# A change to a kernel

A Trainium2 kernel in Tile for eight cores. Each change is traced through the code before it is run; then its result is given, and at the end why.

## The inputs

From the reference program:

~~~python
kernel_name = 'mk_macaron_d1_jaxref_r8_b28879'
_drawn_inputs = setup_float32
def setup_float32(seed: int=0):
    np.random.seed(seed)
    _w = jnp.asarray
    def _L0_attn_setup():
        import jax, jax.numpy as jnp
        import numpy as np
        D_MODEL = 256
        D_HEAD = 128
        N_HEADS = 16
        D_LATENT = 64
        B = 2
        S = 256
        key = jax.random.key(0)
        ks = jax.random.split(key, 6)
        sc = 0.02
        return {'x': jax.random.normal(ks[0], (B, S, D_MODEL), jnp.float32), 'W_down': jax.random.normal(ks[1], (D_LATENT, D_MODEL), jnp.float32) * sc, 'W_uk': jax.random.normal(ks[2], (N_HEADS * D_HEAD, D_LATENT), jnp.float32) * sc, 'W_uv': jax.random.normal(ks[3], (N_HEADS * D_HEAD, D_LATENT), jnp.float32) * sc, 'W_q': jax.random.normal(ks[4], (N_HEADS * D_HEAD, D_MODEL), jnp.float32) * sc, 'W_o': jax.random.normal(ks[5], (D_MODEL, N_HEADS * D_HEAD), jnp.float32) * sc}
    _L0_attn_in = _L0_attn_setup()
    def _L0_ffn_setup():
        import jax, jax.numpy as jnp
        import numpy as np
        import math
        NUM_EXPERTS = 12
        TOP_K = 2
        CAP_FACTOR = 1.25
        key = jax.random.key(0)
        k0, k1, k2, k3, k4 = jax.random.split(key, 5)
        B, S, H, F = (4, 512, 256, 32)
        hidden_states = jax.random.normal(k0, (B, S, H), jnp.float32)
        gate_w = jax.random.normal(k1, (NUM_EXPERTS, H), jnp.float32) * 0.02
        w1 = jax.random.normal(k2, (NUM_EXPERTS, F, H), jnp.float32) * 0.02
        w2 = jax.random.normal(k3, (NUM_EXPERTS, H, F), jnp.float32) * 0.02
        w3 = jax.random.normal(k4, (NUM_EXPERTS, F, H), jnp.float32) * 0.02
        return dict(hidden_states=hidden_states, gate_w=gate_w, w1=w1, w2=w2, w3=w3)
    _L0_ffn_in = _L0_ffn_setup()
    _d = {'L0_attn_x': _L0_attn_in['x'], 'L0_attn_W_down': _L0_attn_in['W_down'], 'L0_attn_W_uk': _L0_attn_in['W_uk'], 'L0_attn_W_uv': _L0_attn_in['W_uv'], 'L0_attn_W_q': _L0_attn_in['W_q'], 'L0_attn_W_o': _L0_attn_in['W_o'], 'L0_ffn_gate_w': _L0_ffn_in['gate_w'], 'L0_ffn_w1': _L0_ffn_in['w1'], 'L0_ffn_w2': _L0_ffn_in['w2'], 'L0_ffn_w3': _L0_ffn_in['w3']}
    _x0 = _d['L0_attn_x']
    _d['L0_attn_x'] = jax.random.normal(jax.random.fold_in(jax.random.key(0), 1), (2, 512, 256), dtype=_x0.dtype)
    del _x0
    return _d
def setup_float32(seed=0):
    import zlib
    import numpy as np
    out = dict(_drawn_inputs(seed))
    spreads = {}
    factors = {'L0_attn_W_down': 7.206,
     'L0_attn_W_uk': 8.0,
     'L0_attn_W_uv': 6.324,
     'L0_attn_W_q': 8.0,
     'L0_attn_W_o': 6.436,
     'L0_ffn_gate_w': 8.0,
     'L0_ffn_w1': 8.0,
     'L0_ffn_w2': 8.0,
     'L0_ffn_w3': 8.0}
    for name, (base, spread) in spreads.items():
        noise = np.random.default_rng([zlib.crc32(name.encode()), seed]).standard_normal(out[name].shape)
        drawn = base * np.exp(spread * noise) if base else spread * noise
        out[name] = jnp.asarray(drawn.astype(out[name].dtype))
    for name, factor in factors.items():
        out[name] = (out[name] * factor).astype(out[name].dtype)
    return out
def setup_inputs():
    return {k: jnp.asarray(v).astype(jnp.bfloat16) for k, v in setup_float32(0).items()}
~~~

## The kernel

This version passes the check below. Lines that stand in the diff are not repeated here, as marked.

~~~python
from concourse import mybir
import concourse.bass as bass
F32 = mybir.dt.float32
F16 = mybir.dt.float16
BF = mybir.dt.bfloat16
U32 = mybir.dt.uint32
ALU = mybir.AluOpType
ACT = mybir.ActivationFunctionType
AX = mybir.AxisListType
MESH = ("core_a", "core_b", "hbm")
NEG = -1.0e30
CAP = 107.0
SHIFT = 16.0
GROUPS = [[0, 1, 2], [3, 4, 5], [6, 7]]
def input_shard_spec():
    return {
        "L0_attn_x": ("core_a", None, None),
        "L0_attn_W_q": (MESH, None),
        "L0_attn_W_uk": (MESH, None),
        "L0_attn_W_uv": (MESH, None),
        "L0_attn_W_o": (None, MESH),
    }
def kernel(tc, ins, outs):
    nc = tc.nc
    out = outs[0]
    V, S, G, T, SP = nc.vector, nc.scalar, nc.gpsimd, nc.tensor, nc.sync
    with tc.sbuf_pool(name="sb", bufs=1) as sb, tc.psum_pool(name="ps", bufs=1) as ps, tc.manual_schedule():
        def big(name):
            return ps.tile([128, 2, 512], F32, name=name, tag="big", bufs=2)
        def small(shape, dt, name):
            return ps.tile(shape, dt, name=name, tag="small", bufs=4)
# ... lines 32 to 46 stand in the diff
            out=w1n[:],
            in_=ins["L0_ffn_w1"][:, :, :].rearrange("e f d -> (e f) d").rearrange("(c p) d -> p c d", p=128),
        )
        SP.dma_start(
            out=w3n[:],
            in_=ins["L0_ffn_w3"][:, :, :].rearrange("e f d -> (e f) d").rearrange("(c p) d -> p c d", p=128),
# ... lines 53 to 59 stand in the diff
        SP.dma_start(out=wq[:], in_=ins["L0_attn_W_q"][:, :].rearrange("(h p) d -> p h d", p=128))
        wuk = st([128, 2, 64], BF, "wuk")
        SP.dma_start(out=wuk[:], in_=ins["L0_attn_W_uk"][:, :].rearrange("(h p) l -> p h l", p=128))
        won = st([128, 2, 256], BF, "won")
        SP.dma_start(out=won[:], in_=ins["L0_attn_W_o"][:, :].rearrange("(c p) d -> p c d", p=128))
        wuv = st([128, 2, 64], BF, "wuv")
        SP.dma_start(out=wuv[:], in_=ins["L0_attn_W_uv"][:, :].rearrange("(h p) l -> p h l", p=128))
        def ones_tile(shape, name, dt=BF, val=1.0, eng=V):
            t = st(shape, dt, name)
            eng.memset(t[:], val)
            return t
        def asel(t, pattern, op, fill, base, cm):
            G.affine_select(out=t, in_=t, pattern=pattern, compare_op=op, fill=fill, base=base, channel_multiplier=cm)
        idb = ones_tile([128, 128], "idb", val=0.0)
        tri = ones_tile([128, 128], "tri")
        ones128 = ones_tile([128, 128], "ones128")
        asel(idb[:], [[-1, 128]], ALU.not_equal, 1.0, 0, 1)
        one1 = ones_tile([128, 1], "one1", F32)
        pid_v = V.partition_id()
        j_v = pid_v % 4
        b4_v = nc.s_assert_within(pid_v - j_v, 0, 4, skip_runtime_bounds_check_because="pid is below 8")
        junk = st([128, 1], F32, "junk")
        S.activation(out=junk[:], in_=one1[:], func=ACT.Silu)
        colk = st([32, 32], F32, "colk")
        keyrow = st([1, 32], F32, "keyrow")
        for t in (keyrow, colk):
            G.iota(t[:], pattern=[[16, 2], [1, 4], [4, 4]], base=0, channel_multiplier=0, allow_small_or_imprecise_dtypes=True)
        iot = st([128, 2, 12], F32, "iot")
        G.iota(iot[:], pattern=[[0, 2], [1, 12]], base=0, channel_multiplier=0, allow_small_or_imprecise_dtypes=True)
        asel(tri[:], [[1, 128]], ALU.is_gt, 0.0, 0, -1)
        asel(tri[:], [[-32, 4], [0, 32]], ALU.is_ge, 0.0, 0, 1)
        selx = st([128, 32], BF, "selx")
        V.tensor_copy(out=selx[:], in_=idb[:, bass.ds(j_v * 32, 32)])
        epst = ones_tile([128, 3, 9], "epst", F32, 0.0)
        V.memset(epst[:, :, 8:9], 256e-5)
        nhalf = ones_tile([128, 1], "nhalf", F32, -0.5)
        mms = [ones_tile([128, 36], "mm%d" % i, val=0.0) for i in range(2)]
        idh = st([128, 128], F16, "idh")
        V.tensor_copy(out=idh[:], in_=idb[:])
        sel = st([24, 384], F16, "sel")
        V.tensor_tensor(
            out=sel[:].rearrange("s (e f) -> s e f", f=32),
            in0=idb[0:24, 0:12].unsqueeze(2).to_broadcast([24, 12, 32]),
            in1=idb[0:24, 12:24].unsqueeze(2).to_broadcast([24, 12, 32]),
            op=ALU.add,
        )
        sgn = ones_tile([128, 2], "sgn", F32, 0.25)
        V.memset(sgn[:, 1:2], -0.25)
        half2 = ones_tile([128, 2], "half2", F32, 0.25)
        with tc.collective(
            replica_groups=[list(range(8))],
            shared_outs=[A_all[:], M_all[:], lat_all[:], cnt1_all[:], cnt3_all[:]] + [t[:] for t in y_alls],
            sems=9,
        ) as cc:
            sA, sM, sL, s1, s3 = cc.sems[:5]
            sY = cc.sems[5:]
            def gather(dst, src, sem, pat, sizes=None):
                inc = cc.remote_dma_broadcast_einops(dst, src, remote_sem=sem, repeat=pat, sizes=sizes)
                cc.wait_inc(sem, inc, acquire=[dst])
            def fill(n, w=128):
                f = big("fill")
                for i in range(n):
# ... lines 122 to 129 stand in the diff
                G.tensor_tensor(out=rstd[:], in0=mv[:, 1:2], in1=nhalf[:], op=ALU.pow)
                return mv, rstd
            def normalize(xin, mv, rstd, name):
                xn = st([128, 256], F16, name + "xn")
                V.tensor_scalar(out=xn[:], in0=xin, scalar1=mv[:, 0:1], scalar2=rstd[:], op0=ALU.subtract, op1=ALU.mult)
                return xn
            def transposed(xn, name):
                xnT = st([128, 2, 128], F16, name + "xnT")
                tp = small([128, 2, 128], F16, name + "tp")
                for c in range(2):
# ... lines 140 to 155 stand in the diff
                V.tensor_sub(out=d[:], in0=top[:, 0:1], in1=top[:, 1:2])
                return m, d
            def count(mm, n):
                cps = small([4, 36], F32, n + "cps")
                T.matmul(cps[:], lhsT=blk[:], rhs=mm[:], start=True, stop=True)
                return cps
            def send_counts(cps, cnt_all, sem, n):
                cmy = st([4, 36], BF, n + "cmy")
                V.tensor_copy(out=cmy[:], in_=cps[:])
                gather(cnt_all[:], cmy[:], sem, "R q f -> S (R q) f")
            def weigh(m, d, rstd, n):
                hr = st([128, 1], F32, n + "hr")
                V.tensor_scalar(out=hr[:], in0=rstd[:], scalar1=0.5, scalar2=None, op0=ALU.mult)
                th = st([128, 1], F32, n + "th")
                S.activation(out=th[:], in_=d[:], func=ACT.Tanh, scale=hr[:])
                rw = st([128, 2], F32, n + "rw")
                V.scalar_tensor_tensor(out=rw[:], in0=sgn[:], scalar=th[:], in1=half2[:], op0=ALU.mult, op1=ALU.add)
                mrw = st([128, 2, 12], F16, n + "mrw")
                V.tensor_tensor(out=mrw[:], in0=m, in1=rw[:].unsqueeze(2).to_broadcast([128, 2, 12]), op=ALU.mult)
                return mrw
            def weights_T(mrw, n):
                mps = small([24, 128], F16, n + "mps")
                transp(mps[:], mrw[:].rearrange("p k e -> p (k e)"), idh[:])
                mT = st([24, 128], F16, n + "mT")
                S.copy(out=mT[:], in_=mps[:])
                return mT
            def kept(cnt_all, mm, mT, n):
                pos = small([24, 128], F32, n + "pos")
                T.matmul(pos[:], lhsT=mm[:, 12:36], rhs=tri[:], start=True, stop=False)
                T.matmul(pos[:], lhsT=cnt_all[:, 12:36], rhs=pre[:].rearrange("q k i -> q (k i)"), start=False, stop=False)
                T.matmul(pos[:], lhsT=cnt_all[:, 0:24], rhs=ones128[0:32, :], start=False, stop=True)
                cT = st([24, 128], F16, n + "cT")
                V.scalar_tensor_tensor(out=cT[:], in0=pos[:], scalar=CAP, in1=mT[:], op0=ALU.is_lt, op1=ALU.mult)
                return cT
            def hidden_mm(xnT, n, k):
                hp = small([128, 2, 128], F32, n + "hp")
                for m in range(2):
                    for c in range(2):
                        T.matmul(hp[:, m, :], lhsT=w13T[:, m, c, k * 128 : k * 128 + 128], rhs=xnT[:, c, :], start=(c == 0), stop=(c == 1))
                return hp
            def hidden_p(hp, n, k):
                h1 = st([128, 128], F32, n + "h1_%d" % k)
                S.copy(out=h1[:], in_=hp[:, 0, :])
                p = st([128, 128], F32, n + "p_%d" % k)
                V.tensor_tensor(out=p[:], in0=hp[:, 1, :], in1=h1[:], op=ALU.mult)
                return p
            def hidden_u(p, n, k):
                u = st([128, 128], F16, n + "u_%d" % k)
                S.activation(out=u[:], in_=p[:], func=ACT.Silu)
                return u
            def combine(us, cT, yp, n):
                ces = []
                for k in range(3):
# ... lines 209 to 223 stand in the diff
                for k in range(4):
                    T.matmul(
                        xtp[:, c, 32 * k : 32 * k + 32],
                        lhsT=xb[:, k, c * 128 : c * 128 + 128],
                        rhs=selx[:],
                        start=True,
# ... lines 230 to 250 stand in the diff
                wps = wpsb[:, m, 0:384].bitcast(BF).rearrange("p (c f) -> p c f", c=2)
                for c in range(2):
                    for k in range(3):
# ... lines 254 to 305 stand in the diff
                for h in range(2):
                    T.matmul(Aps[:, c, h, :], lhsT=wq[:, h, c * 128 : c * 128 + 128], rhs=wuk[:, h, :], start=True, stop=True)
            S.activation(out=A_my[:], in_=Aps[:], func=ACT.Copy, scale=128.0**-0.5)
            gather(A_all[:], A_my[:].rearrange("p c h l -> p (c h l)"), sA, "R p f -> S p R f")
            wdT = st([128, 2, 128], BF, "wdT")
# ... lines 311 to 346 stand in the diff
                T.matmul(lps[:], lhsT=wdT[:, c, :], rhs=xnT2[:, c, :], start=(c == 0), stop=(c == 1))
            lat_my = st([128, 128], F16, "lat_my")
            V.tensor_copy(out=lat_my[:], in_=lps[:])
            gather(lat_all[:], lat_my[:], sL, "R p f -> S p R f")
            qT = st([128, 8, 128], F16, "qT")
            for g in range(2):
                qps = small([128, 4, 128], F32, "qps")
                for r in range(4):
                    for c in range(2):
                        T.matmul(
                            qps[:, r, :],
                            lhsT=A_all[:, g * 4 + r, c * 128 : c * 128 + 128],
                            rhs=xnT2[:, c, :],
                            start=(c == 0),
                            stop=(c == 1),
# ... lines 362 to 390 stand in the diff
            scores(*steps[0])
            scores(*steps[1])
            lvp = small([128, 4, 64], F16, "lvp")
            for k in range(4):
                transp(lvp[:, k, :], lat[0:64, k].rearrange("p j i -> p (j i)"), idh[0:64, 0:64])
            V.tensor_copy(out=latv[:, :, 0:64], in_=lvp[:])
            def project(g):
                pairs = GROUPS[g]
                tpc = small([128, len(pairs), 128], F16, "tpc")
                for r in range(len(pairs)):
                    transp(tpc[:, r, :], cns[g][:, 2 * r : 2 * r + 2, :].rearrange("p h l -> p (h l)"), idh[:])
# ... lines 402 to 467 stand in the diff
                gather(y_alls[k][:], y[32 * k : 32 * k + 32, :], sY[k], "R (h s) f -> S (R h) s f", dict(h=4, s=8))
        outv = out[:, :, :].rearrange("b (k m s) d -> k b m (s d)", k=4, s=8)
        for k in range(4):
            (SP, S, G, SP)[k].dma_start(
                out=outv[k], in_=y_alls[k][:].rearrange("p s d -> p (s d)")
            )
~~~

## The check

Each version is built for the chip and then run in the instruction-level simulator with its race detector on. The run must end, and the outputs must be finite and agree with the reference within bounds. A version can fail by a data race, a semaphore race, a deadlock, NaN or inf, wrong values, a read of memory that it has not written, or a refusal by the build. The simulator fills memory that was never written with NaN and refuses most reads of bytes that still belong to an earlier tile. Tile gives a tile its slot at its first write; tiles of one tag take their slots in the order in which the code first writes them, while other ready work may be reordered; a deadlock over slots is found when the kernel is built.

## Change 1, to the kernel above

~~~diff
--- before.py
+++ after.py
@@ -32,15 +32,15 @@
         def st(shape, dt, name):
             return sb.tile(shape, dt, name=name)
         A_all = st([128, 8, 256], F16, "A_all")
-        M_all = st([128, 8, 256], F16, "M_all")
+        M_all = st([128, 8, 268], F16, "M_all")
         lat_all = st([128, 8, 128], F16, "lat_all")
         cnt1_all = st([32, 36], BF, "cnt1_all")
         cnt3_all = st([32, 36], BF, "cnt3_all")
         y_alls = [st([32, 8, 256], BF, "y_all%d" % k) for k in range(4)]
         xb = st([128, 4, 256], BF, "xb")
-        SP.dma_start(out=xb[:], in_=ins["L0_attn_x"][0, :, :].rearrange("(k p) d -> p k d", p=128))
+        S.dma_start(out=xb[:], in_=ins["L0_attn_x"][0, :, :].rearrange("(k p) d -> p k d", p=128))
         gw = st([12, 256], BF, "gw")
-        S.dma_start(out=gw[:], in_=ins["L0_ffn_gate_w"][:, :])
+        SP.dma_start(out=gw[:], in_=ins["L0_ffn_gate_w"][:, :])
         w1n = st([128, 3, 256], BF, "w1n")
         w3n = st([128, 3, 256], BF, "w3n")
         S.dma_start(
@@ -53,7 +53,7 @@
         )
         w2n = st([128, 2, 12, 32], BF, "w2n")
         for t in range(2):
-            SP.dma_start(out=w2n[:, t], in_=ins["L0_ffn_w2"][:, :, :].rearrange("e (p t) f -> t p e f", t=2)[t])
+            SP.dma_start(out=w2n[:, t], in_=ins["L0_ffn_w2"][:, :, :].rearrange("e (t p) f -> t p e f", t=2)[t])
         wdn = st([64, 256], BF, "wdn")
         SP.dma_start(out=wdn[:], in_=ins["L0_attn_W_down"][:, :])
         wq = st([128, 2, 256], BF, "wq")
@@ -122,8 +122,9 @@
                     T.matmul(f[:, 0, 0:w], lhsT=ones128[:], rhs=ones128[:, 0:w], start=True, stop=True)
             def transp(dst_ps, src, ident):
                 T.transpose(dst_ps, src, ident)
-            def stats(xin, i, name):
+            def stats_a(xin, i):
                 V.bn_stats(out=epst[:, i, 0:6], in_=xin)
+            def stats_b(i, name):
                 mv = st([128, 2], F32, name + "mv")
                 V.bn_aggr(out=mv[:], in_=epst[:, i, :])
                 rstd = st([128, 1], F32, name + "rstd")
@@ -140,16 +141,13 @@
                     transp(tp[:, c, :], xn[:, c * 128 : c * 128 + 128], idh[:])
                 V.tensor_copy(out=xnT[:], in_=tp[:])
                 return xnT
-            def top2(xT_, gT_, mv, mm, n):
-                lgp = small([128, 12], F32, n + "lgp")
-                for c in range(2):
-                    T.matmul(lgp[:], lhsT=xT_[:, c, :], rhs=gT_[:, c, :], start=(c == 0), stop=(c == 1))
-                lg = st([128, 12], F32, n + "lg")
-                V.scalar_tensor_tensor(out=lg[:], in0=nGs[:], scalar=mv[:, 0:1], in1=lgp[:], op0=ALU.mult, op1=ALU.add)
+            def top2(lg, mm, n, between=lambda i: None):
                 top = st([128, 8], F32, n + "top")
-                V.max(out=top[:], in_=lg[:])
+                V.max(out=top[:], in_=lg)
+                between(0)
                 idx = st([128, 8], U32, n + "idx")
-                V.max_index(out=idx[:], in_max=top[:], in_values=lg[:])
+                V.max_index(out=idx[:], in_max=top[:], in_values=lg)
+                between(1)
                 m = mm[:, 12:36].rearrange("p (k e) -> p k e", k=2)
                 V.tensor_tensor(out=m, in0=iot[:], in1=idx[:, 0:2].unsqueeze(2).to_broadcast([128, 2, 12]), op=ALU.is_equal)
                 d = st([128, 1], F32, n + "d")
@@ -209,15 +207,40 @@
                     ce = small([128, 128], F32, n + "ce")
                     T.matmul(ce[:], lhsT=sel[:, k * 128 : k * 128 + 128], rhs=cT[:], start=True, stop=True)
                     ces.append(ce)
-                for k in range(3):
-                    hs = st([128, 128], F16, n + "hs_%d" % k)
+                hss = [st([128, 128], F16, n + "hs_%d" % k) for k in range(3)]
+                for k, hs in enumerate(hss):
                     V.tensor_tensor(out=hs[:], in0=ces[k][:], in1=us[k][:], op=ALU.mult)
-                    T.matmul(yp[:], lhsT=hs[:], rhs=w2T[:, k, :], start=False, stop=(k == 2), skip_group_check=True)
+                    T.matmul(yp, lhsT=hs[:], rhs=w2T[:, k, :], start=False, stop=(k == 2), skip_group_check=True)
+                return hss
             blkf = st([128, 4], F32, "blkf")
             V.tensor_reduce(out=blkf[:], in_=idb[:].rearrange("p (q i) -> p q i", i=32), axis=AX.X, op=ALU.add)
             blk = st([128, 4], BF, "blk")
             V.tensor_copy(out=blk[:], in_=blkf[:])
-            fill(18)
+            fill(14)
+            gT = st([128, 2, 12], BF, "gT")
+            gps = small([128, 2, 16], BF, "gps")
+            for c in range(2):
+                transp(gps[:, c, 0:12], gw[:, c * 128 : c * 128 + 128], idb[0:12, 0:12])
+            V.tensor_copy(out=gT[:], in_=gps[:, :, 0:12])
+            Gs_ps = small([128, 12], F32, "Gs_ps")
+            for c in range(2):
+                T.matmul(Gs_ps[:], lhsT=ones128[:], rhs=gT[:, c, :], start=(c == 0), stop=(c == 1))
+            fill(5)
+            gcf = st([128, 2, 12], F32, "gcf")
+            V.scalar_tensor_tensor(
+                out=gcf[:],
+                in0=Gs_ps[:].unsqueeze(1).to_broadcast([128, 2, 12]),
+                scalar=-1.0 / 256.0,
+                in1=gT[:],
+                op0=ALU.mult,
+                op1=ALU.add,
+            )
+            gc = st([128, 2, 2, 12], BF, "gc")
+            V.tensor_copy(out=gc[:, 0], in_=gcf[:])
+            V.tensor_tensor(out=gc[:, 1], in0=gcf[:], in1=gc[:, 0], op=ALU.subtract)
+            def gated(ps_, lhs, start=True, stop=True):
+                for i, (c, q) in enumerate([(0, 0), (1, 0), (0, 1), (1, 1)]):
+                    T.matmul(ps_, lhsT=lhs(c), rhs=gc[:, q, c, :], start=start and i == 0, stop=stop and i == 3, skip_group_check=True)
             xT = st([128, 2, 128], BF, "xT")
             xtp = small([128, 2, 128], F32, "xtp")
             for c in range(2):
@@ -230,21 +253,12 @@
                         stop=True,
                     )
             S.copy(out=xT[:], in_=xtp[:])
-            gT = st([128, 2, 12], BF, "gT")
-            gps = small([128, 2, 16], BF, "gps")
-            for c in range(2):
-                transp(gps[:, c, 0:12], gw[:, c * 128 : c * 128 + 128], idb[0:12, 0:12])
-            V.tensor_copy(out=gT[:], in_=gps[:, :, 0:12])
             x0 = big("x0")[:, 0, 0:256]
             for k in range(4):
                 T.matmul(x0[32 * k : 32 * k + 32, :], lhsT=selx[:], rhs=xb[:, k, :], start=True, stop=True, tile_position=(0, 32 * k))
-            mv1, rstd1 = stats(x0, 0, "l1")
-            Gs_ps = small([128, 12], F32, "Gs_ps")
-            for c in range(2):
-                T.matmul(Gs_ps[:], lhsT=ones128[:], rhs=gT[:, c, :], start=(c == 0), stop=(c == 1))
-            nGs = st([128, 12], F32, "nGs")
-            S.activation(out=nGs[:], in_=Gs_ps[:], func=ACT.Copy, scale=-1.0)
-            m1, d1 = top2(xT, gT, mv1, mms[0], "r1")
+            lgp1 = small([128, 12], F32, "lgp1")
+            gated(lgp1[:], lambda c: xT[:, c, :])
+            stats_a(x0, 0)
             w13T = st([128, 2, 2, 384], BF, "w13T")
             wpsb = big("wps")
             def w13(m, wn):
@@ -254,52 +268,51 @@
                         transp(wps[:, c, k * 128 : k * 128 + 128], wn[:, k, c * 128 : c * 128 + 128], idb[:])
                 S.copy(out=w13T[:, m], in_=wps)
             w13(1, w3n)
+            ln1 = []
+            m1, d1 = top2(lgp1[:], mms[0], "r1", lambda i: ln1.extend(stats_b(0, "l1")) if i == 0 else None)
+            mv1, rstd1 = ln1
+            w13(0, w1n)
+            idf = st([128, 128], F32, "idf")
+            V.tensor_copy(out=idf[:], in_=idb[:])
+            cps1 = count(mms[0], "r1")
             xn1 = normalize(x0, mv1, rstd1, "l1")
-            cps1 = count(mms[0], "r1")
             send_counts(cps1, cnt1_all, s1, "r1")
+            fill(3)
+            xnT1 = transposed(xn1, "l1")
             mrw1 = weigh(m1, d1, rstd1, "r1")
+            w2T = st([128, 3, 256], BF, "w2T")
+            w2ps = big("w2ps")[:, 0, 0:384].bitcast(BF).rearrange("p (c h) -> p c h", c=3)
+            for c in range(3):
+                for t in range(2):
+                    transp(w2ps[:, c, t * 128 : t * 128 + 128], w2n[:, t, 4 * c : 4 * c + 4, :].rearrange("p e f -> p (e f)"), idb[:])
+            S.copy(out=w2T[:, 0], in_=w2ps[:, 0])
+            hps = [hidden_mm(xnT1, "f1", k) for k in range(3)]
             key_ps = small([32, 1], F32, "key_ps")
             T.matmul(key_ps[:], lhsT=keyrow[:], rhs=one1[0:1, :], start=True, stop=True)
             key = st([32, 1], F32, "key")
             V.tensor_copy(out=key[:], in_=key_ps[:])
             pre8 = st([32, 32], BF, "pre8")
             V.tensor_scalar(out=pre8[:], in0=colk[:], scalar1=key[:], scalar2=None, op0=ALU.is_gt)
+            ps1 = [hidden_p(hps[0], "f1", 0)]
             pre = st([32, 4, 32], BF, "pre")
             V.tensor_copy(out=pre[:], in_=pre8[:, bass.ds(pid_v * 4, 4)].unsqueeze(2).to_broadcast([32, 4, 32]))
+            V.tensor_copy(out=w2T[:, 1], in_=w2ps[:, 1])
+            ps1.append(hidden_p(hps[1], "f1", 1))
+            us1 = [hidden_u(ps1[0], "f1", 0)]
+            mT1 = weights_T(mrw1, "r1")
+            ps1.append(hidden_p(hps[2], "f1", 2))
+            V.tensor_copy(out=w2T[:, 2], in_=w2ps[:, 2])
+            us1 += [hidden_u(ps1[k], "f1", k) for k in (1, 2)]
             Ps = []
             for g, pairs in enumerate(GROUPS):
                 Ps.append([st([128, len(pairs), 2, 128], BF, "P_%d_%d" % (g, k)) for k in range(4)])
                 for k in range(1, 4):
                     G.memset(Ps[g][k][:, :, :, 0 : 32 * k], 0.0)
-            mr = ones_tile([128, 32], "mr", val=NEG)
-            for h in (0, 64):
-                asel(mr[h : h + 64, :], [[-1, 32]], ALU.is_gt, 0.0, 0, 1)
-            w13(0, w1n)
-            xnT1 = transposed(xn1, "l1")
-            mT1 = weights_T(mrw1, "r1")
-            hps = [hidden_mm(xnT1, "f1", k) for k in range(3)]
-            w2T = st([128, 3, 256], BF, "w2T")
-            w2ps = big("w2ps")[:, 0, 0:384].bitcast(BF).rearrange("p (c t h) -> p c t h", c=3, t=2)
-            for c in range(3):
-                for t in range(2):
-                    transp(w2ps[:, c, t, :], w2n[:, t, 4 * c : 4 * c + 4, :].rearrange("p e f -> p (e f)"), idb[:])
-            wm = ones_tile([128, 224], "wm", val=0.0)
-            nshift = ones_tile([128, 1], "nshift", F32, -SHIFT)
-            for h in (0, 64):
-                V.tensor_copy(out=wm[h : h + 32, 96:128], in_=idb[h : h + 32, h : h + 32])
-                V.memset(wm[h + 32 : h + 33, 128:224], 1.0)
-            ml = st([128, 128], BF, "ml")
-            off = nc.s_assert_within(96 - j_v * 32, 0, 96, skip_runtime_bounds_check_because="j is below 4")
-            V.tensor_copy(out=ml[:], in_=wm[:, bass.ds(off, 128)])
-            idf = st([128, 128], F32, "idf")
-            V.tensor_copy(out=idf[:], in_=idb[:])
-            gTf = st([128, 2, 12], F32, "gTf")
-            V.tensor_copy(out=gTf[:], in_=gT[:])
-            latv = st([128, 4, 65], BF, "latv")
-            V.memset(latv[:, :, 64:65], 1.0)
-            ps1 = [hidden_p(hps[k], "f1", k) for k in range(3)]
-            V.tensor_copy(out=w2T[:].rearrange("p c (h t) -> p c t h", t=2), in_=w2ps)
-            us1 = [hidden_u(ps1[k], "f1", k) for k in range(3)]
+            w2g_ps = small([128, 3, 12], F32, "w2g_ps")
+            for k in range(3):
+                gated(w2g_ps[:, k], lambda c: w2n[:, c, 4 * k : 4 * k + 4, :].rearrange("p e f -> p (e f)"))
+            w2g = st([128, 3, 12], F16, "w2g")
+            V.tensor_copy(out=w2g[:], in_=w2g_ps[:])
             A_my = st([128, 2, 2, 64], F16, "A_my")
             Aps = small([128, 2, 2, 64], F32, "Aps")
             for c in range(2):
@@ -311,36 +324,45 @@
             wdps = small([128, 2, 64], BF, "wdps")
             for c in range(2):
                 transp(wdps[:, c, :], wdn[:, c * 128 : c * 128 + 128], idb[0:64, 0:64])
-            yp1 = small([128, 256], F32, "yp1")
+            yp1 = big("yp1")[:, 0, 0:256]
             for k in range(4):
                 T.matmul(yp1[32 * k : 32 * k + 32, :], lhsT=selx[:], rhs=xb[:, k, :], start=True, stop=False, tile_position=(0, 32 * k), skip_group_check=True)
             cT1 = kept(cnt1_all, mms[0], mT1, "r1")
-            combine(us1, cT1, yp1, "c1")
-            mv2, rstd2 = stats(yp1[:], 1, "l2")
-            x1 = st([128, 256], F32, "x1")
-            S.copy(out=x1[:], in_=yp1[:])
-            for hh in range(2):
-                V.tensor_copy(out=wdT[:, :, hh * 64 : hh * 64 + 64], in_=wdps[:])
             woT = st([128, 2, 256], BF, "woT")
             wops = small([128, 2, 256], BF, "wops")
             for h in range(2):
                 for c in range(2):
                     transp(wops[:, h, c * 128 : c * 128 + 128], won[:, c, h * 128 : h * 128 + 128], idb[:])
-            V.tensor_copy(out=woT[:], in_=wops[:])
-            M_my = st([128, 256], F16, "M_my")
-            Mps = small([128, 256], F32, "Mps")
+            S.copy(out=woT[:], in_=wops[:])
+            hss1 = combine(us1, cT1, yp1, "c1")
+            stats_a(yp1, 1)
+            mv2, rstd2 = stats_b(1, "l2")
+            x1 = st([128, 256], F32, "x1")
+            S.copy(out=x1[:], in_=yp1)
+            for hh in range(2):
+                V.tensor_copy(out=wdT[:, :, hh * 64 : hh * 64 + 64], in_=wdps[:])
+            Gw_ps = small([128, 2, 12], F32, "Gw_ps")
             for h in range(2):
-                T.matmul(Mps[h * 64 : h * 64 + 64, :], lhsT=wuv[:, h, :], rhs=woT[:, h, :], start=True, stop=True)
+                gated(Gw_ps[:, h], lambda c: won[:, c, h * 128 : h * 128 + 128])
+            Gw = st([128, 2, 12], F16, "Gw")
+            V.tensor_copy(out=Gw[:], in_=Gw_ps[:])
+            M_my = st([128, 268], F16, "M_my")
+            Mps = small([128, 268], F32, "Mps")
+            for h in range(2):
+                T.matmul(Mps[h * 64 : h * 64 + 64, 0:256], lhsT=wuv[:, h, :], rhs=woT[:, h, :], start=True, stop=True)
+            aps2 = small([128, 268], F32, "aps")
+            aps, lg3 = aps2[:, 0:256], aps2[:, 256:268]
+            T.matmul(aps, lhsT=idf[:], rhs=x1[:], start=True, stop=False, skip_group_check=True)
+            for h in range(2):
+                T.matmul(Mps[h * 64 : h * 64 + 64, 256:268], lhsT=wuv[:, h, :], rhs=Gw[:, h, :], start=True, stop=True)
             S.copy(out=M_my[:], in_=Mps[:])
             gather(M_all[:], M_my[:], sM, "R p f -> S p R f")
             S.activation(out=junk[:], in_=x1[:, 0:1], func=ACT.Exp)
-            xn2 = normalize(yp1[:], mv2, rstd2, "l2")
-            aps2 = small([128, 2, 256], F32, "aps")
-            aps, apsT = aps2[:, 0], aps2[:, 1].rearrange("p (c t) -> p c t", c=2)
-            T.matmul(aps, lhsT=idf[:], rhs=x1[:], start=True, stop=False, skip_group_check=True)
-            for c in range(2):
-                T.matmul(apsT[:, c], lhsT=x1[:, c * 128 : c * 128 + 128], rhs=idf[:], start=False, stop=False, skip_group_check=True)
-            fill(4)
+            gated(lg3, lambda c: xT[:, c, :], start=False, stop=False)
+            for k in range(3):
+                T.matmul(lg3, lhsT=hss1[k][:], rhs=w2g[:, k, :], start=False, stop=False, skip_group_check=True)
+            xn2 = normalize(yp1, mv2, rstd2, "l2")
+            fill(5)
             xnT2 = transposed(xn2, "l2")
             lps = small([128, 128], F32, "lps")
             for c in range(2):
@@ -362,29 +384,46 @@
                         )
                 S.copy(out=qT[:, 4 * g : 4 * g + 4, :], in_=qps[:])
             fill(10)
+            wm = ones_tile([128, 224], "wm", val=0.0)
+            nshift = ones_tile([128, 1], "nshift", F32, -SHIFT)
+            for h in (0, 64):
+                V.tensor_copy(out=wm[h : h + 32, 96:128], in_=idb[h : h + 32, h : h + 32])
+                V.memset(wm[h + 32 : h + 33, 128:224], 1.0)
+            ml = st([128, 128], BF, "ml")
+            off = nc.s_assert_within(96 - j_v * 32, 0, 96, skip_runtime_bounds_check_because="j is below 4")
+            V.tensor_copy(out=ml[:], in_=wm[:, bass.ds(off, 128)])
+            latv = st([128, 4, 65], BF, "latv")
+            V.memset(latv[:, :, 64:65], 1.0)
+            mr = ones_tile([128, 32], "mr", val=NEG)
+            for h in (0, 64):
+                asel(mr[h : h + 64, :], [[-1, 32]], ALU.is_gt, 0.0, 0, 1)
             lat = st([128, 4, 4, 32], F16, "lat")
             V.tensor_copy(
                 out=lat[:].rearrange("p k j i -> p j k i"),
                 in_=lat_all[:, bass.ds(b4_v, 4), :].rearrange("p j (k i) -> p j k i", i=32),
             )
-            steps = [(g, k) for g in range(len(GROUPS)) for k in range(4)]
+            steps = [(g, ks) for g in range(len(GROUPS)) for ks in ((0,), (1,), (2, 3))]
             scs = {}
-            def scores(g, k):
-                pairs, n = GROUPS[g], 128 - 32 * k
-                sc = big("sc")
-                lk = lat[:, k].rearrange("p j i -> p (j i)")
-                for h in range(2):
-                    hp = slice(64 * h, 64 * h + 64)
-                    scv = sc[:, h, 0 : len(pairs) * n].rearrange("p (r t) -> p r t", t=n)
-                    T.matmul(scv, lhsT=lk[hp], rhs=qT[hp, pairs[0] : pairs[-1] + 1, 32 * k : 128], start=True, stop=False)
-                    T.matmul(
-                        scv[:, :, 0:32],
-                        lhsT=ml[hp, :],
-                        rhs=mr[hp, :].unsqueeze(1).to_broadcast([64, len(pairs), 32]),
-                        start=False,
-                        stop=True,
-                    )
-                scs[g, k] = sc
+            def scores(g, ks):
+                pairs, sc, at = GROUPS[g], big("sc"), 0
+                for k in ks:
+                    n = 128 - 32 * k
+                    lk = lat[:, k].rearrange("p j i -> p (j i)")
+                    scv = sc[:, :, at : at + len(pairs) * n].rearrange("p h (r t) -> p h r t", t=n)
+                    at += len(pairs) * n
+                    for h in range(2):
+                        hp = slice(64 * h, 64 * h + 64)
+                        T.matmul(scv[:, h], lhsT=lk[hp], rhs=qT[hp, pairs[0] : pairs[-1] + 1, 32 * k : 128], start=True, stop=False)
+                    for h in range(2):
+                        hp = slice(64 * h, 64 * h + 64)
+                        T.matmul(
+                            scv[:, h, :, 0:32],
+                            lhsT=ml[hp, :],
+                            rhs=mr[hp, :].unsqueeze(1).to_broadcast([64, len(pairs), 32]),
+                            start=False,
+                            stop=True,
+                        )
+                    scs[g, k] = scv
             ctxT = st([128, 8, 128], F16, "ctxT")
             ctx = {}
             cns = {}
@@ -402,66 +441,67 @@
                 V.tensor_copy(out=ctxT[:, pairs[0] : pairs[-1] + 1, :], in_=tpc[:])
                 def out_proj():
                     for r in pairs:
-                        for c in range(2):
-                            T.matmul(apsT[:, c], lhsT=M_all[:, r, c * 128 : c * 128 + 128], rhs=ctxT[:, r, :], start=False, stop=(r == 7), skip_group_check=True)
+                        T.matmul(lg3, lhsT=ctxT[:, r, :], rhs=M_all[:, r, 256:268], start=False, stop=(r == 7), skip_group_check=True)
                     for r in pairs:
-                        T.matmul(aps, lhsT=ctxT[:, r, :], rhs=M_all[:, r, :], start=False, stop=(r == 7), skip_group_check=True)
+                        T.matmul(aps, lhsT=ctxT[:, r, :], rhs=M_all[:, r, 0:256], start=False, stop=(r == 7), skip_group_check=True)
                 return out_proj
-            Pts = {}
-            for t, (g, k) in enumerate(steps):
-                pairs, n = GROUPS[g], 128 - 32 * k
+            for t, (g, ks) in enumerate(steps):
+                pairs = GROUPS[g]
                 nh = 2 * len(pairs)
-                if k == 0:
+                last = g == len(GROUPS) - 1
+                if ks[0] == 0:
                     ctx[g] = small([128, nh, 65], F32, "ctx%d" % g)
-                P = Ps[g][k]
-                S.activation(
-                    out=P[:, :, :, 32 * k : 128].rearrange("p r h t -> p h r t"),
-                    in_=scs[g, k][:, :, 0 : len(pairs) * n].rearrange("p h (r t) -> p h r t", t=n),
-                    func=ACT.Exp,
-                    bias=nshift[:],
-                )
+                for k in ks:
+                    S.activation(
+                        out=Ps[g][k][:, :, :, 32 * k : 128].rearrange("p r h t -> p h r t"),
+                        in_=scs[g, k],
+                        func=ACT.Exp,
+                        bias=nshift[:],
+                    )
                 if t + 2 < len(steps):
                     scores(*steps[t + 2])
-                if k == 1 and g > 0:
+                if ks[0] == 1 and g > 0:
                     outp = project(g - 1)
-                if k == 2 and g > 0:
-                    outp()
-                for hd in range(nh):
-                    T.matmul(
-                        ctx[g][:, hd, :],
-                        lhsT=P[:, hd // 2, hd % 2, :],
-                        rhs=latv[:, k, :],
-                        start=(k == 0 and hd == 0),
-                        stop=(k == 3 and hd == nh - 1),
-                        skip_group_check=True,
-                    )
-                if k == 3:
+                for k in ks:
+                    for hd in range(nh):
+                        T.matmul(
+                            ctx[g][:, hd, :],
+                            lhsT=Ps[g][k][:, hd // 2, hd % 2, :],
+                            rhs=latv[:, k, :],
+                            start=(k == 0 and hd == 0),
+                            stop=(k == 3 and hd == nh - 1),
+                            skip_group_check=True,
+                        )
+                    if k == 2 and g > 0:
+                        outp()
+                if ks[-1] == 3:
                     rz = st([128, nh], F32, "rz%d" % g)
                     V.reciprocal(out=rz[:], in_=ctx[g][:, :, 64])
                     cns[g] = st([128, nh, 64], F16, "cn%d" % g)
                     V.tensor_tensor(out=cns[g][:], in0=ctx[g][:, :, 0:64], in1=rz[:].unsqueeze(2).to_broadcast([128, nh, 64]), op=ALU.mult)
-                    S.activation(out=junk[:], in_=P[:, 0, 0, 96:97], func=ACT.Silu) if g == len(GROUPS) - 1 else None
+            S.activation(out=junk[:], in_=Ps[2][3][:, 0, 0, 96:97], func=ACT.Silu)
+            fill(6)
             project(len(GROUPS) - 1)()
-            x2T = st([128, 2, 128], F32, "x2T")
-            S.copy(out=x2T[:], in_=apsT)
-            mv3, rstd3 = stats(aps, 2, "l3")
+            m3, d3 = top2(lg3, mms[1], "r3", lambda i: stats_a(aps, 2) if i == 1 else None)
+            mv3, rstd3 = stats_b(2, "l3")
             x2 = st([128, 256], F32, "x2")
             S.copy(out=x2[:], in_=aps)
-            m3, d3 = top2(x2T, gTf, mv3, mms[1], "r3")
             cps3 = count(mms[1], "r3")
+            send_counts(cps3, cnt3_all, s3, "r3")
+            fill(6)
+            yp3 = small([128, 256], F32, "yp3")
+            T.matmul(yp3[:], lhsT=idf[:], rhs=x2[:], start=True, stop=False, skip_group_check=True)
             xn3 = normalize(aps, mv3, rstd3, "l3")
-            send_counts(cps3, cnt3_all, s3, "r3")
             xnT3 = transposed(xn3, "l3")
             mrw3 = weigh(m3, d3, rstd3, "r3")
             hps = [hidden_mm(xnT3, "f3", k) for k in range(3)]
+            mT3 = weights_T(mrw3, "r3")
             ps3 = [hidden_p(hps[k], "f3", k) for k in range(2)]
-            yp3 = small([128, 256], F32, "yp3")
-            T.matmul(yp3[:], lhsT=idf[:], rhs=x2[:], start=True, stop=False, skip_group_check=True)
-            mT3 = weights_T(mrw3, "r3")
+            us3 = [hidden_u(ps3[0], "f3", 0)]
+            cT3 = kept(cnt3_all, mms[1], mT3, "r3")
             ps3.append(hidden_p(hps[2], "f3", 2))
-            us3 = [hidden_u(ps3[k], "f3", k) for k in range(3)]
-            cT3 = kept(cnt3_all, mms[1], mT3, "r3")
-            combine(us3, cT3, yp3, "c3")
+            us3 += [hidden_u(ps3[k], "f3", k) for k in (1, 2)]
+            combine(us3, cT3, yp3[:], "c3")
             y = st([128, 256], BF, "y")
             V.tensor_copy(out=y[:], in_=yp3[:])
             for k in range(4):
~~~

### Trace

1. The diff, hunk by hunk.
 - M_all grows to [128, 8, 268]. The xb and gw loads swap queues. w2n is loaded as `e (t p) f`.
 - `stats` splits into `stats_a`/`stats_b`; `top2` takes ready logits and a `between` hook.
 - `combine` takes an AP and returns its hs tiles.
 - gT, Gs_ps and new gcf, gc (bf16 high and low parts) and `gated` come early; lgp1 replaces lgp.
 - The first FFN is reordered, w2T is copied in three parts, and w2g is new.
 - yp1 moves from tag small to big. Gw is new, Mps/M_my have 268 columns, and aps2 holds aps (0:256) and lg3 (256:268).
 - wm, ml, latv and mr move down. Scores merge k = 2 and 3 into one big tile.
 - The tail routes from lg3; yp3 and mT3 move earlier.

2. w2 layout. w2n[p,t,e,f] is now w2[e, 128t+p, f]. The transpose into `w2ps[:, c, t * 128 : t * 128 + 128]` puts h = 128t+p at its natural column, so plain copies of `w2ps[:, 0]`, `[:, 1]`, `[:, 2]` give the former w2T. 384 fp32 words bitcast to 768 bf16 = 3×256. Shapes agree.

3. Is the new routing the same arithmetic? Gs_ps sums gT over both chunks and 128 partitions, so gcf = g − mean(g). Then x·gc = x·g − mean(x)·sum(g), which is what `nGs`, `mv` and `lgp` formed. gc[:, 0] is the bf16 rounding and gc[:, 1] the residual; `gated` runs (c,q) = (0,0), (1,0), (0,1), (1,1), start on the first only. rstd still enters through `weigh`. The logits agree up to rounding.

4. Is lg3 the same logit of x2? Three parts: xT·gc; hs·w2g, with w2g[ef] = Σ_h w2[ef,h] gc[h] from `w2n[:, c, 4 * k : 4 * k + 4, :]`, whose p is h inside chunk c; and ctxT·M_all[:, r, 256:268], where Gw[j,h] = Σ W_o[c·128+p, h·128+j] gc[p,c] and Mps = wuvᵀ·Gw. All three match x1 plus attention. w2g and Gw round to fp16, so a near-tied expert could flip where the fp32 x2T path did not. The attention part already passed through fp16 M. This is a small numerical risk.

5. Written bits in aps2. `T.matmul(aps, lhsT=idf[:], rhs=x1[:], start=True` clears the bits of the whole bank on four quadrants. The first `gated(lg3, ..., start=False` finds columns 256:268 clear and overwrites, and later matmuls add. The Trainium skill's PSUM page states this idiom for disjoint columns, and matmuls complete in program order. No later start lands in that bank, and r == 7 stops both. In Mps the second start at 256:268 clears bits of finished columns only; data stays. This closes.

6. Operands. V.max and max_index read lgp1 and lg3 in PSUM, with top in SBUF: one PSUM tensor. gcf has Gs_ps in PSUM and gT in SBUF. `G.tensor_tensor(out=rstd` stays in SBUF. Matmuls mixing wuv (bf16) with Gw (fp16) resemble the existing hs (fp16) with w2T (bf16). M_my and M_all both have 268 columns, so the gather pattern holds. Each output into Mps and aps2 is within 268 fp32 = 1072 bytes, inside one bank.

7. Same-bank readers. S copies w2ps[:, 0] while V copies [:, 1]; S copies aps while V reads lg3 or aps. Each pair belongs to one tile, and same-bank pairs of two engines within one tensor are serialized. No collision follows.

8. Scores. For ks = (2, 3) and three pairs: 3·64 + 3·32 = 288 columns; k = 0 needs 384; both ≤ 512. h = 0 and h = 1 use different row tiles but different banks, as sc[:, h] is 2 KiB. k = 3 starts after k = 2's stops, so clearing its bits loses nothing. The nine steps run two ahead: scores(t+2) follows the exps of step t, which free its slot. At t = 0 the slots hold steps 0 and 1; at t = 4 step 6 takes the slot of 4; the last scores call is at t = 6. `outp` is set at ks = (1,) and used at k = 2 in the next step.

9. Moved producers. pre is written before `kept(cnt1_all`; idf before the aps matmul; nshift, ml and mr before the first scores or exp; latv's ones column before ctx. ln1 is filled by between(0) before it is unpacked.

10. Big slots (2). Fills have no reader. x0 and wps are live together; x0 ends at xn1 and wps at the w13(0) copy, both before fill(3) and w2ps. yp1 ends at xn2, before fill(5). No shortage.

11. Small slots (4), first half. gps, Gs_ps, xtp, lgp1; then cps1, tp, hp0 to hp2, key_ps, each after a reader that frees a slot. mps for r1 follows `hidden_p(hps[0]`. In combine wdps plus three ce tiles makes 4; formerly yp1 made 5, so ce2 had to wait for hs_0, which stands later in the code. That passing case shows the order of code is not kept strictly across engines.

12. Small slots, tail. yp3 is written before tp. After xn3, x2, cmy and xnT3, the live tiles are yp3, hp0, hp1, hp2 = 4. Next stands `mT3 = weights_T(mrw3, "r3")`, whose mps is a fifth, ahead of `ps3 = [hidden_p(hps[k], "f3", k) for k in range(2)]`. Does this lock? mps waits for hp0's release, which needs `S.copy(out=h1[:], in_=hp[:, 0, :])` and V's product. In the code S meets `S.copy(out=mT[:], in_=mps[:])` first. If S kept code order, mT would wait on mps, mps on hp0, and hp0 on h1 behind mT: a cycle.

13. Step 12 turns on whether h1's copy may go ahead of mT's. Only first writes of one tag are held to code order. h1 and p are SBUF tiles without a shared slot, their input hp0 is complete, and mT's copy is not ready. Ready work may be reordered, so h1 then p run, hp0 frees, and mps takes its slot. None of these needs mps. `tc.manual_schedule()` could bind each engine to code order; the printed lines do not settle this.

14. Remaining tail. pos has yp3, hp2 and perhaps mps beside it; ce tiles follow hidden_p of hp2. These fit.

15. Weighing. Arithmetic, written bits, banks and gathers close. The riskiest new access is mps as the fifth small tile, closed by the readiness of `S.copy(out=h1[:], in_=hp[:, 0, :])`; if the schedule holds S to code order, it is a deadlock at build. Near-tied routing from fp16 w2g and Gw ranks behind. The forecast is a pass, with the deadlock as main doubt.

Verdict before the run: it passes the check (chance of passing: 66 in 100).

### Result

The version deadlocked.

~~~text
concourse.bass_interp.DeadlockException: Deadlock detected!
Tile r3mps_791 (needed by I-792, InstMatmult from kernel.py::124) is waiting for a slot of tag 'small' of pool 'ps' (bufs=4); all of that tag's slots are held by f3hp_776, f3hp_781, f3hp_786, yp3_759.
If the tiles on a line above must be live at the same time, raise bufs= for their tag or give some of them another tag.
Core 0, ins I-794, InstTensorCopy from kernel.py::178 deadlocked waiting for instruction I-792, InstMatmult from kernel.py::124 to complete in instruction I-794
Core 0, ins I-796, InstTensorCopy from kernel.py::196 deadlocked waiting for instruction I-794, InstTensorCopy from kernel.py::178 to start in instruction I-796
Core 0, ins I-798, InstTensorTensor from kernel.py::198 deadlocked waiting for instruction I-796, InstTensorCopy from kernel.py::196 to complete in instruction I-798
Core 0, ins I-800, InstTensorCopy from kernel.py::196 deadlocked waiting for instruction I-796, InstTensorCopy from kernel.py::196 to start in instruction I-800
Core 0, ins I-802, InstTensorTensor from kernel.py::198 deadlocked waiting for instruction I-800, InstTensorCopy from kernel.py::196 to complete in instruction I-802
Core 0, ins I-802, InstTensorTensor from kernel.py::198 deadlocked waiting for instruction I-798, InstTensorTensor from kernel.py::198 to start in instruction I-802
Core 0, ins I-804, InstActivation from kernel.py::202 deadlocked waiting for instruction I-798, InstTensorTensor from kernel.py::198 to complete in instruction I-804
Core 0, ins I-804, InstActivation from kernel.py::202 deadlocked waiting for instruction I-800, InstTensorCopy from kernel.py::196 to start in instruction I-804
Core 0, ins I-806, InstMatmult from kernel.py::182 deadlocked waiting for instruction I-792, InstMatmult from kernel.py::124 to start in instruction I-806
Core 0, ins I-807, InstMatmult from kernel.py::183 deadlocked waiting for instruction I-
~~~

## Trying a fix

Step 12 found it: r3mps_791 is the fifth tile behind yp3_759, f3hp_776, f3hp_781 and f3hp_786. I-796, the first h1 copy, waits for I-794 to start, so code order binds. The transpose must follow the copies and products that free a slot.

~~~diff
--- before.py
+++ after.py
@@ -496,6 +496,6 @@
             mrw3 = weigh(m3, d3, rstd3, "r3")
             hps = [hidden_mm(xnT3, "f3", k) for k in range(3)]
+            ps3 = [hidden_p(hps[k], "f3", k) for k in range(2)]
             mT3 = weights_T(mrw3, "r3")
-            ps3 = [hidden_p(hps[k], "f3", k) for k in range(2)]
             us3 = [hidden_u(ps3[0], "f3", 0)]
             cT3 = kept(cnt3_all, mms[1], mT3, "r3")
~~~

Both early products now precede mT3, so hp0 and hp1 free two slots: mps takes one and pos the other, beside yp3 and hp2. hp2's product and the readers of mps and pos then free three slots for the ce tiles. No tile or arithmetic changes. What remains is what the deadlock hid: the third routing's fp16 w2g and Gw terms could flip a near-tied expert, and the final comparison has not been reached. Chance of passing: 85 in 100.

The patched version passed the check.

The run confirms that the patched version passes the check, including the final comparison against the reference, which the deadlock had hidden; it was not run on a chip. The patch cures the fault and gives up only the place of `mT3` ahead of the first two products. The code shows a nearer place: directly after `hidden_p(hps[0], "f3", 0)` and before the second product, which keeps part of that move. No run tested that.

## Why change 1 failed

The deciding rule, which the message shows for this kernel under its `tc.manual_schedule()`, is that a later instruction of an engine waits for the earlier one to start, ready or not. A slot held by a tile whose reader stands behind the waiting instruction on that engine is therefore not freed while that instruction waits; if all of that tag's slots are held so, directly or through others, none is ever freed.

In the earlier kernel `ps3 = [hidden_p(hps[k], "f3", k) for k in range(2)]` came before both yp3 and `weights_T`, so hp0 and hp1 could be released first.

On a chip. The build stops while the instructions are being ordered, so no program exists and nothing reaches a chip.

The trace in hindsight. Step 13 dismissed the cycle of step 12: "Ready work may be reordered, so h1 then p run, hp0 frees". That assumed the scheduler was free on S, although the kernel opens with `tc.manual_schedule()`, which step 13 itself names and then sets aside. Its sentences "Only first writes of one tag are held to code order" and "None of these needs mps" are false here for the same reason: h1's copy stands behind mT's copy on S, and mT's copy needs mps. Step 15 repeats the error where it calls the mps access "closed by the readiness" of h1's copy.

Step 11 is true as far as it goes, but it lends step 13 no support. In the earlier kernel's `combine`, wdps, yp1, ce0 and ce1 fill the four slots, so ce2 did have to wait. ce2's matmul waits on the tensor engine for `hs_0` on V, which reads ce0 and `us[0]`, needs nothing that stands behind ce2, and frees ce0. Order across engines differs while each engine keeps its own, so that pass was no evidence of reordering within one engine.

The second risk, fp16 `w2g` and `Gw` near ties, is also in the patched version, which agreed with the reference within the bounds.

To carry over. When a change under `tc.manual_schedule()` moves a PSUM tile's first write earlier, count the tag's live tiles there and check that each release needed, and each instruction that this release waits for, stands, on its own engine, before any instruction that waits for the new tile, directly or through others.
